# A change to a kernel

A Trainium2 kernel in Tile for eight cores. Each change is traced through the code before it is run; then its result is given, and at the end why.

## The inputs

From the reference program:

~~~python
kernel_name = 'mk_audio_tower_d1_tok_audfeat2048_r4_b63ad5'
~~~

The reference program's inputs, by name, type and shape, before any split over the cores:

~~~text
x: bfloat16 [128, 375, 64]
L0_tok_W: bfloat16 [1024, 512]
L0_tok_b: bfloat16 [512]
L0_tok_g1: bfloat16 [1024]
L0_tok_b1: bfloat16 [1024]
L0_tok_g2: bfloat16 [512]
L0_tok_b2: bfloat16 [512]
L0_attn_Wq: bfloat16 [512, 16, 128]
L0_attn_Wk: bfloat16 [512, 4, 128]
L0_attn_Wv: bfloat16 [512, 4, 128]
L0_attn_Wo: bfloat16 [2048, 512]
L0_ffn_gate_w: bfloat16 [512, 8]
L0_ffn_w1: bfloat16 [8, 512, 448]
L0_ffn_w2: bfloat16 [8, 448, 512]
L0_ffn_w3: bfloat16 [8, 512, 448]
L0_ffn_sw1: bfloat16 [512, 448]
L0_ffn_sw2: bfloat16 [448, 512]
L0_ffn_sw3: bfloat16 [512, 448]
L0_ffn_expert_bias: bfloat16 [8]
~~~

## The kernel

This version passes the check below.

~~~python
from contextlib import ExitStack
from concourse import mybir
from concourse.dve_ops import TENSOR_MUL_SAT
import concourse.bass as bass
from concourse.masks import make_identity
from concourse.replica_groups import get_cc_xor_peer_info
F32 = mybir.dt.float32
F32R = mybir.dt.float32r
F16 = mybir.dt.float16
I32 = mybir.dt.int32
ET = mybir.EngineType
BF = mybir.dt.bfloat16
ACT = mybir.ActivationFunctionType
ALU = mybir.AluOpType
AX = mybir.AxisListType
NB = 16
NP = 23
NT = NB * NP
TS = [(0, 128), (128, 128), (256, 112)]
H, G, D = 16, 4, 128
E, HID = 8, 448
KB = 1024
EW = 3584 + 2048
def input_shard_spec():
    return {"x": (("core_a", "core_b", "hbm"), None, None)}
def kernel(tc, ins, outs):
    nc = tc.nc
    out = outs[0]
    x = ins["x"]
    with tc.sbuf_pool(name="wexp", bufs=1) as o1, tc.sbuf_pool(name="ovB", bufs=1) as ob, \
         tc.sbuf_pool(name="ovC", bufs=1) as oc, \
         tc.sbuf_pool(name="wts", bufs=1) as wp, tc.sbuf_pool(name="act", bufs=1) as ap, \
         tc.sbuf_pool(name="tmp", bufs=2) as tp, tc.psum_pool(name="ps", bufs=1) as pp:
        nc.scalar.preload_act_table_set("natural_log_exp_and_others")
        ident = wp.tile([128, 128], BF, name="ident")
        make_identity(nc, ident[:])
        xt = [o1.tile([128, 1024], BF, name=f"xt{i}", offset=2 * KB * i) for i in range(3)]
        wtok = o1.tile([128, 8, 512], BF, name="wtok", offset=6 * KB)
        wr = o1.tile([128, 8, 512], F32R, name="wr", offset=14 * KB)
        xT = o1.tile([128, 8, NT], F32R, name="xT", offset=30 * KB)
        def load_x(q, i, row, b0, nb, p0, np_):
            src = x[b0:b0 + nb, p0 * 16:(p0 + np_) * 16, :].rearrange("b (p i) f -> b p (i f)", i=16)
            dst = xt[i][row:row + nb * np_, :]
            if nb == 1:
                q.dma_start(out=dst, in_=src[0])
            else:
                q.dma_start(out=dst.rearrange("(b p) f -> b p f", p=np_), in_=src)
        vecs = wp.tile([16, 128], BF, name="vecs")
        brow = wp.tile([1, 512], BF, name="brow")
        pieces = []
        for b in range(NB):
            t0 = b * NP
            while t0 < (b + 1) * NP:
                i = t0 // 128
                t1 = min((b + 1) * NP, (i + 1) * 128)
                pieces.append((i, t0 - i * 128, b, 1, t0 - b * NP, t1 - t0))
                t0 = t1
        nc.sync.dma_start(out=vecs[0:8, :], in_=ins["L0_tok_g1"].rearrange("(k p) -> k p", p=128))
        nc.scalar.dma_start(out=vecs[8:16, :], in_=ins["L0_tok_b1"].rearrange("(k p) -> k p", p=128))
        wsrc = ins["L0_tok_W"].rearrange("(k p) h -> p k h", p=128)
        qs = [nc.sync, nc.scalar]
        for j in range(4):
            load_x(qs[j % 2], *pieces[j])
        for j in range(4, 12):
            load_x(nc.gpsimd, *pieces[j])
        for j in range(4):
            (nc.scalar if j == 1 else nc.sync).dma_start(out=wtok[:, 2 * j:2 * j + 2, :], in_=wsrc[:, 2 * j:2 * j + 2, :])
        for j in range(12, len(pieces)):
            load_x(nc.sync, *pieces[j])
        nc.gpsimd.dma_start(out=brow[:], in_=ins["L0_tok_b"].rearrange("(o h) -> o h", o=1))
        bc = o1.tile([128, 2, 512], BF, name="bc", offset=42 * KB)
        for j, nm in enumerate(["L0_tok_g2", "L0_tok_b2"]):
            nc.sync.dma_start(out=bc[:, j, :], in_=ins[nm][:].partition_broadcast(128))
        ebias = wp.tile([128, 8], BF, name="ebias")
        nc.gpsimd.dma_start(out=ebias[:], in_=ins["L0_ffn_expert_bias"][:].partition_broadcast(128))
        wg = wp.tile([128, 4, 8], BF, name="wg")
        nc.gpsimd.dma_start(out=wg[:], in_=ins["L0_ffn_gate_w"].rearrange("(k p) e -> p k e", p=128))
        wk = ob.tile([128, 4, 512], BF, name="wk", offset=0)
        nc.sync.dma_start(out=wk[:], in_=ins["L0_attn_Wk"].rearrange("(k p) h d -> p k (h d)", p=128))
        wv = ob.tile([128, 4, 512], BF, name="wv", offset=4 * KB)
        nc.sync.dma_start(out=wv[:], in_=ins["L0_attn_Wv"].rearrange("(k p) h d -> p k (h d)", p=128))
        wq = [oc.tile([128, 4, 512], BF, name=f"wq{g}", offset=4 * g * KB) for g in range(G)]
        qsrc = ins["L0_attn_Wq"].rearrange("(k p) h d -> p k (h d)", p=128)
        for g in range(G):
            nc.sync.dma_start(out=wq[g][:], in_=qsrc[:, :, g * 512:(g + 1) * 512])
        wo = [ob.tile([128, 4, 512], BF, name=f"wo{g}", offset=(8 + 4 * g) * KB) for g in range(G)]
        osrc = ins["L0_attn_Wo"].rearrange("(h p) c -> p h c", p=128)
        for g in range(G):
            nc.sync.dma_start(out=wo[g][:], in_=osrc[:, 4 * g:4 * g + 4, :])
        def load_ffn(t, s1, s3, s2):
            a = t[:, 0:3584].rearrange("p (k c) -> p k c", k=4)
            c = t[:, 3584:EW].rearrange("p (k c) -> p k c", k=4)
            s1 = s1.rearrange("(k p) h -> p k h", p=128)
            s3 = s3.rearrange("(k p) h -> p k h", p=128)
            nc.sync.dma_start(out=a[:, :, 0:384], in_=s1[:, :, 0:384])
            nc.sync.dma_start(out=a[:, :, 512:896], in_=s3[:, :, 0:384])
            nc.sync.dma_start(out=a[:, :, 384:448], in_=s3[:, :, 384:448])
            nc.sync.dma_start(out=a[:, :, 448:512], in_=s1[:, :, 384:448])
            nc.sync.dma_start(out=c[:, 0:3, :], in_=s2[0:384, :].rearrange("(k p) c -> p k c", p=128))
            nc.sync.dma_start(out=c[0:64, 3, :], in_=s2[384:448, :])
        wsh = wp.tile([128, EW], BF, name="wsh")
        load_ffn(wsh[:], ins["L0_ffn_sw1"], ins["L0_ffn_sw3"], ins["L0_ffn_sw2"])
        identF = wp.tile([128, 128], F32, name="identF")
        nc.vector.tensor_copy(identF[:], ident[:])
        ones = wp.tile([128, 128], BF, name="ones")
        nc.vector.memset(ones[:], 1.0)
        eps6 = wp.tile([128, 1], F32, name="eps6")
        nc.vector.memset(eps6[:], 1e-6)
        eps5 = wp.tile([128, 1], F32, name="eps5")
        nc.vector.memset(eps5[:], 1e-5)
        lnsc = wp.tile([128, 1], F32, name="lnsc")
        nc.vector.memset(lnsc[:], -0.5 * 4.852030263919617)
        iota8 = wp.tile([128, 3, 8], F32, name="iota8")
        nc.gpsimd.iota(iota8[:], pattern=[[0, 3], [1, 8]], base=0, channel_multiplier=0,
                       allow_small_or_imprecise_dtypes=True)
        wgr = wp.tile([128, 4, 8], F32R, name="wgr")
        tri = wp.tile([128, 128], BF, name="tri")
        nc.gpsimd.memset(tri[:], 1.0)
        nc.gpsimd.affine_select(tri[:], tri[:], pattern=[[1, 128]], compare_op=ALU.is_gt, fill=0.0, base=0,
                                channel_multiplier=-1)
        ones8 = wp.tile([128, 8], F32, name="ones8")
        nc.vector.memset(ones8[:], 1.0)
        slotid = wp.tile([128, 6], F32, name="slotid")
        nc.gpsimd.iota(slotid[:], pattern=[[128, 6]], base=0, channel_multiplier=1, allow_small_or_imprecise_dtypes=True)
        rsel = wp.tile([2, 2, 128], F32R, name="rsel")
        nc.gpsimd.tensor_copy(rsel[:], identF[0:2, 0:2].unsqueeze(2).to_broadcast([2, 2, 128]))
        def rstd_of(var, eps, P, nm):
            r = tp.tile([128, 1], F32, name="rs_" + nm, tag="rstd", bufs=6)
            nc.scalar.activation(r[:P], var, ACT.Ln, bias=eps[:P])
            nc.scalar.activation(r[:P], r[:P], ACT.Exp, scale=-0.5)
            return r
        def stats(src_chunks, P):
            nch = len(src_chunks)
            st = tp.tile([128, nch, 6], F32, name="st", tag=f"st{nch}", bufs=3)
            for j, s in enumerate(src_chunks):
                nc.vector.bn_stats(st[:P, j, :], s)
            mv = tp.tile([128, 2], F32, name="mv", tag="mv", bufs=6)
            nc.vector.bn_aggr(mv[:P], st[:P])
            return mv
        def neg_mean_rstd(mv, r, P):
            nb = tp.tile([128, 1], F32, name="nb", tag="nb", bufs=4)
            nc.vector.tensor_scalar(nb[:P], mv[:P, 0:1], r[:P], -1.0, ALU.mult, ALU.mult)
            return nb
        h1 = [ap.tile([128, 512], F32, name=f"h1_{i}") for i in range(3)]
        OC = 16 * KB
        xqT = oc.tile([128, 4, NT], BF, name="xqT", offset=OC)
        xqP = oc.tile([128, 4, NB, 32], BF, name="xqP", offset=OC + 3 * KB)
        kT = oc.tile([128, G, NT], BF, name="kT", offset=OC + 7 * KB)
        vt = oc.tile([128, 4, 512], BF, name="vt", offset=OC + 10 * KB)
        PB = 55 * KB
        oT = oc.tile([128, H, NT], BF, name="oT", offset=OC + 14 * KB)
        gb = wp.tile([128, 16], F32, name="gb")
        gbr = o1.tile([128, 8, 128], BF, name="gbr", offset=49 * KB)
        nc.vector.memset(gbr[:], 0.0)
        pick1 = wp.tile([1, 128], BF, name="pick1")
        nc.vector.memset(pick1[:], 0.0)
        nc.vector.memset(pick1[:, 1:2], 1.0)
        cs = o1.tile([2, 512], F32R, name="cs", offset=47 * KB)
        mstack = ExitStack()
        mstack.enter_context(tc.manual_schedule(engines={ET.PE, ET.DVE, ET.Activation}))
        warm = o1.tile([128, 512], BF, name="warm", offset=60 * KB)
        nc.vector.memset(warm[:], 0.0)
        pwm = pp.tile([128, 512], F32, name="pwm", tag="mm", bufs=4)
        for j in range(10):
            nc.tensor.matmul(pwm[:], warm[:, 0:128], warm[:], start=True, stop=True)
        pv_ = pp.tile([128, 16], BF, name="pvec", tag="mm", bufs=4)
        nc.tensor.transpose(pv_[:], vecs[:], ident[0:16, 0:16])
        nc.vector.tensor_copy(gb[:], pv_[:])
        nc.vector.tensor_copy(gbr[:, :, 0:2], pv_[:].rearrange("p (t k) -> p k t", t=2))
        mx_, ep_ = {}, {}
        ptrs = {}
        def xt_t(i, q):
            t0, P = TS[i]
            ptr = pp.tile([128, 4, 128], BF, name="ptr", tag="mm", bufs=4)
            for k in range(4):
                nc.tensor.transpose(ptr[:, k, :P], xt[i][:P, (4 * q + k) * 128:(4 * q + k + 1) * 128], ident[:P, :P])
            ptrs[i, q] = ptr
        def xt_e(i, q):
            t0, P = TS[i]
            fn = nc.vector.tensor_copy if (i, q) == (0, 0) else nc.scalar.copy
            fn(xT[:, 4 * q:4 * q + 4, t0:t0 + P], ptrs[i, q][:, :, :P])
        def emit_stats(i):
            t0, P = TS[i]
            mv = stats([xt[i][:P, 0:512], xt[i][:P, 512:1024]], P)
            ms = tp.tile([128, 2], F32, name="ms", tag="ms", bufs=3)
            nc.vector.tensor_scalar_mul(ms[:P, 0:1], mv[:P, 0:1], -1.0)
            epb = tp.tile([128, 1], F32, name="epb", tag="epb", bufs=3)
            nc.vector.tensor_scalar(epb[:P], mv[:P, 1:2], 1e-6, 1e-6, ALU.add, ALU.mult)
            ep_[i] = epb
            mx_[i] = (ms, mv)
        def emit_std(i):
            t0, P = TS[i]
            ms, mv = mx_[i]
            nc.scalar.activation(ms[:P, 1:2], mv[:P, 1:2], ACT.Ln, bias=eps6[:P])
            nc.scalar.activation(ms[:P, 1:2], ms[:P, 1:2], ACT.Exp, scale=0.5)
            mx_[i] = ms
        def emit_al(i):
            t0, P = TS[i]
            pm = pp.tile([2, 128], F32, name="pm", tag="mm", bufs=4)
            nc.tensor.transpose(pm[:, :P], mx_[i][:P, :], identF[:P, :P])
            al = tp.tile([2, 128], F32R, name="al", tag="al", bufs=3)
            nc.vector.tensor_copy(al[:, :P], pm[:, :P])
            mx_[i] = al
        def conv(k):
            if k == 7:
                nc.gpsimd.tensor_scalar(wr[:, k, :], wtok[:, k, :], gb[:, k:k + 1], None, ALU.mult)
            elif k in (1, 3, 5):
                nc.vector.tensor_scalar_mul(wr[:, k, :], wtok[:, k, :], gb[:, k:k + 1])
            else:
                nc.scalar.activation(wr[:, k, :], wtok[:, k, :], ACT.Copy, scale=gb[:, k:k + 1])
        pcs = pp.tile([128, 512], F32, name="pcs", tag="S")
        pw = [pp.tile([128, 512], F32, name=f"ps{i}", tag=f"wo{i}") for i in range(3)]
        def mm_tok(i, k):
            t0, P = TS[i]
            nc.tensor.matmul(pw[i][:P], xT[:, k, t0:t0 + P], wr[:, k, :], start=(k == 0), stop=False)
        def aug(i):
            t0, P = TS[i]
            nc.tensor.matmul(pw[i][:P], mx_[i][:, :P], cs[:], start=False, stop=True)
        mvs, rr, xqs = {}, {}, {}
        def st_a(i):
            t0, P = TS[i]
            mv = stats([pw[i][:P]], P)
            r = tp.tile([128, 1], F32, name="rs_b", tag="rstd", bufs=6)
            nc.scalar.activation(r[:P], mv[:P, 1:2], ACT.Ln, bias=ep_[i][:P])
            nc.scalar.activation(r[:P], r[:P], ACT.Exp, scale=-0.5)
            mvs[i], rr[i] = mv, r
        hhs = {}
        pts = {}
        def st_h(i):
            t0, P = TS[i]
            hh = o1.tile([128, 512], F32, name=f"hh{i}", offset=(51 + 2 * i) * KB)
            nc.vector.scalar_tensor_tensor(hh[:P], pw[i][:P], mvs[i][:P, 0:1], bc[:P, 0, :], ALU.subtract, ALU.mult)
            hhs[i] = hh
        def st_g(i):
            t0, P = TS[i]
            nc.vector.scalar_tensor_tensor(h1[i][:P], hhs[i][:P], rr[i][:P], bc[:P, 1, :], ALU.mult, ALU.add)
        def st_c(i):
            t0, P = TS[i]
            mv = stats([h1[i][:P]], P)
            rr[i] = rstd_of(mv[:P, 1:2], eps5, P, "c")
            mvs[i] = mv
        def st_n(i):
            t0, P = TS[i]
            xq = o1.tile([128, 512], BF, name=f"xq{i}", offset=(57 + i) * KB)
            if i < 1:
                nb = neg_mean_rstd(mvs[i], rr[i], P)
                nc.scalar.activation(xq[:P], h1[i][:P], ACT.Identity, bias=nb[:P], scale=rr[i][:P])
            else:
                nc.vector.tensor_scalar(xq[:P], h1[i][:P], mvs[i][:P, 0:1], rr[i][:P], ALU.subtract, ALU.mult)
            pt2 = pp.tile([128, 4, 128], BF, name="pt2", tag="mm", bufs=4)
            for k in range(4):
                nc.tensor.transpose(pt2[:, k, :P], xq[:P, k * 128:(k + 1) * 128], ident[:P, :P])
            pts[i] = pt2
        def st_e(i):
            t0, P = TS[i]
            nc.scalar.copy(xqT[:, :, t0:t0 + P], pts[i][:, :, :P])
        h2 = h1
        xfT = oc.tile([128, 4, NT], BF, name="xfT", offset=0)
        xfB = oc.tile([128, 3, 512], BF, name="xfB", offset=9 * KB)
        xfR = oc.tile([128, 4, 384], F32R, name="xfR", offset=3 * KB)
        def mm_bank():
            return pp.tile([128, 512], F32, name="mmb", tag="mm", bufs=4)
        pso = [None] * 3
        def emit_res(i):
            t0, P = TS[i]
            pso[i] = pp.tile([128, 512], F32, name=f"pso{i}", tag=f"wo{i}", bufs=1)
            nc.tensor.matmul(pso[i][:P], identF[:P, :P], h1[i][:P], start=True, stop=False)
        def csum(k):
            nc.tensor.matmul(pcs[:], gbr[:, k, :], wtok[:, k, :], start=(k == 0), stop=False)
        warmb = pwm
        def idle(n):
            for _ in range(n):
                nc.tensor.matmul(warmb[:], warm[:, 0:128], warm[:], start=True, stop=True)
        for q in range(2):
            xt_t(0, q)
            xt_e(0, q)
        idle(4)
        conv(0)
        conv(1)
        emit_stats(0)
        conv(2)
        conv(3)
        for k in range(4):
            csum(k)
            mm_tok(0, k)
        emit_std(0)
        conv(4)
        conv(5)
        conv(6)
        conv(7)
        emit_stats(1)
        for k in range(4, 8):
            csum(k)
        emit_al(0)
        nc.tensor.matmul(pcs[:], pick1[:], brow[:], start=False, stop=True)
        nc.scalar.copy(cs[:], pcs[0:2, :])
        emit_std(1)
        emit_stats(2)
        for k in range(4, 8):
            mm_tok(0, k)
        aug(0)
        xt_t(1, 0)
        xt_e(1, 0)
        xt_t(1, 1)
        xt_e(1, 1)
        st_a(0)
        emit_al(1)
        xt_t(2, 0)
        xt_e(2, 0)
        mm_tok(1, 0)
        mm_tok(1, 1)
        xt_t(2, 1)
        xt_e(2, 1)
        st_h(0)
        emit_std(2)
        for k in range(2, 8):
            mm_tok(1, k)
        aug(1)
        st_g(0)
        for k in range(4):
            mm_tok(2, k)
        st_c(0)
        st_a(1)
        st_h(1)
        emit_al(2)
        for k in range(4, 8):
            mm_tok(2, k)
        aug(2)
        emit_res(0)
        st_n(0)
        st_g(1)
        st_c(1)
        emit_res(1)
        st_e(0)
        st_a(2)
        st_n(1)
        st_e(1)
        st_h(2)
        st_g(2)
        st_c(2)
        idle(2)
        nc.gpsimd.memset(xqP[:, :, :, NP:32], 0.0)
        ks = []
        pkb = [mm_bank() for _ in range(2)]
        KR = o1.tile([128, G, NT], BF, name="KR", offset=60 * KB)
        KSQ = o1.tile([128, G, NT], BF, name="KSQ", offset=63 * KB)
        ks = [(KR[:, g, :], KSQ[:, g, :]) for g in range(G)]
        def k_mm(g, dst, c0, c1):
            for k in range(4):
                nc.tensor.matmul(dst, wk[:, k, g * 128:(g + 1) * 128], xqT[:, k, c0:c1], start=(k == 0), stop=(k == 3))
        kp = [pkb[g // 2][:, 256 * (g % 2):256 * (g % 2) + 256] for g in range(G)]
        k_mm(0, kp[0], 0, 256)
        k_mm(1, kp[1], 0, 256)
        k_mm(2, kp[2], 0, 256)
        k_mm(3, kp[3], 0, 256)
        def bank(p):
            return p[:, 0:512].rearrange("p (g c) -> p g c", g=2)
        nc.scalar.copy(KR[:, 0:2, 0:256], bank(pkb[0]))
        nc.scalar.activation(KSQ[:, 0:2, 0:256], bank(pkb[0]), ACT.Square)
        st_n(2)
        nc.vector.tensor_copy(KR[:, 2:4, 0:256], bank(pkb[1]))
        nc.vector.tensor_mul(KSQ[:, 2:4, 0:256], KR[:, 2:4, 0:256], KR[:, 2:4, 0:256])
        st_e(2)
        nc.gpsimd.tensor_copy(xqP[:, :, :, 0:NP], xqT[:].rearrange("p k (b t) -> p k b t", t=NP))
        emit_res(2)
        pk2 = mm_bank()
        for g in range(G):
            k_mm(g, pk2[:, 112 * g:112 * g + 112], 256, NT)
        nc.vector.tensor_copy(KR[:, :, 256:NT], pk2[:, 0:448].rearrange("p (g c) -> p g c", g=4))
        nc.scalar.activation(KSQ[:, :, 256:NT], KR[:, :, 256:NT], ACT.Square)
        mstack.close()
        prob = [o1.tile([92, NB, 32], BF, name=f"prob{g}", offset=PB + g * KB) for g in range(G)]
        for g in range(G):
            nc.gpsimd.memset(prob[g][:], 0.0)
        wx = {}
        def load_expert(e):
            wx[e] = o1.tile([128, EW], BF, name=f"wx{e}", offset=11 * e * KB)
            nc.gpsimd.memset(wx[e][64:128, EW - 512:EW], 0.0)
            load_ffn(wx[e][:], ins["L0_ffn_w1"][e], ins["L0_ffn_w3"][e], ins["L0_ffn_w2"][e])
        for e in (6, 7, 0, 1, 2, 3, 4):
            load_expert(e)
        mstack = ExitStack()
        mstack.enter_context(tc.manual_schedule(engines={ET.PE, ET.DVE, ET.Activation}))
        rks = {}
        def k2a(g):
            kr, ksq = ks[g]
            pks = pp.tile([128, 512], F32, name="pks", tag="S", bufs=1)
            nc.tensor.matmul(pks[:, :NT], ones[:], ksq, start=True, stop=True)
            rk = tp.tile([128, NT], F32, name="rk", tag="rk", bufs=2)
            nc.scalar.activation(rk[:], pks[:, :NT], ACT.Ln, bias=eps6[:], scale=1.0 / 128)
            nc.scalar.activation(rk[:], rk[:], ACT.Exp, scale=-0.5)
            rks[g] = rk
        def k2b(g):
            nc.vector.tensor_mul(kT[:, g, :], ks[g][0], rks[g][:])
        def emit_v(bb):
            pvv = mm_bank()
            for k in range(4):
                nc.tensor.matmul(pvv[:], xqP[:, k, 4 * bb:4 * bb + 4, :], wv[:, k, :], start=(k == 0), stop=(k == 3))
            nc.scalar.copy(vt[:, bb, :], pvv[:])
        st_ = {}
        def emit_q(g, hh_):
            if hh_ == 0:
                st_["q", g] = (tp.tile([128, NB, 4, NP], BF, name="qT", tag="qT"),
                               tp.tile([128, NB, 4, NP], BF, name="qsq", tag="qsq"))
            qT, qsq = st_["q", g]
            pq = mm_bank()
            for k in range(4):
                nc.tensor.matmul(pq[:, :NT], wq[g][:, k, hh_ * 128:(hh_ + 1) * 128], xqT[:, k, :NT],
                                 start=(k == 0), stop=(k == 3))
            pqv = pq[:, :NT].rearrange("p (b t) -> p b t", t=NP)
            if hh_ == 0 or (g == 0 and hh_ == 2):
                nc.vector.tensor_copy(qT[:, :, hh_, :], pqv)
            else:
                nc.scalar.copy(qT[:, :, hh_, :], pqv)
        def emit_qsq(g):
            qT, qsq = st_["q", g]
            nc.vector.tensor_mul(qsq[:], qT[:], qT[:])
        def s_mm(g):
            qT, qsq = st_["q", g]
            pS = pp.tile([92, 512], F32, name="pS", tag="S", bufs=1)
            S = pS[:, 0:NT].rearrange("p (b t) -> p b t", t=NP)
            pr = pS[:, NT:NT + NB]
            for b in range(NB):
                nc.tensor.matmul(S[:, b, :], qT[:, b], kT[:, g, b * NP:(b + 1) * NP],
                                 start=True, stop=True)
            for b in range(NB):
                nc.tensor.matmul(pr[:, b:b + 1], qsq[:, b], ones[:, 0:1], start=True, stop=True)
            rq = tp.tile([92, NB], F32, name="rq", tag="rq")
            nc.scalar.activation(rq[:], pr, ACT.Ln, bias=eps6[:92], scale=1.0 / 128)
            nc.scalar.activation(rq[:], rq[:], ACT.Exp, bias=lnsc[:92], scale=-0.5)
            st_["S", g] = (S, rq)
        def s_max(g):
            S, rq = st_["S", g]
            mx = tp.tile([92, NB], F32, name="mx", tag="mx")
            nc.vector.reduce_max(mx[:], S, axis=AX.X)
            sc = tp.tile([92, NB, NP], F32, name="sc", tag="sc")
            nc.vector.tensor_sub(sc[:], S, mx[:].unsqueeze(2).to_broadcast([92, NB, NP]))
            st_["s", g] = sc
        def s_exp(g):
            sc, (S, rq) = st_["s", g], st_["S", g]
            nc.vector.tensor_mul(sc[:], sc[:], rq[:].unsqueeze(2).to_broadcast([92, NB, NP]))
            nc.scalar.activation(sc[:], sc[:], ACT.Exp)
        def emit_p(g):
            sc = st_["s", g]
            sm = tp.tile([92, NB], F32, name="sm", tag="sm")
            nc.vector.reduce_sum(sm[:], sc[:], axis=AX.X)
            nc.vector.reciprocal(sm[:], sm[:])
            nc.vector.tensor_mul(prob[g][:, :, 0:NP], sc[:], sm[:].unsqueeze(2).to_broadcast([92, NB, NP]))
        def emit_t(g):
            pT = pp.tile([128, 4, 92], BF, name="pT", tag="mm", bufs=4)
            for bb in range(4):
                nc.tensor.transpose(pT[:, bb, :], prob[g][:, 4 * bb:4 * bb + 4, :], ident[:92, :92])
            PT = tp.tile([128, 4, 92], BF, name="PT", tag="PT")
            nc.vector.tensor_copy(PT[:], pT[:])
            st_["t", g] = PT
        def emit_pv(g):
            PT = st_["t", g]
            for j in range(4):
                po = mm_bank()
                for bb in range(4):
                    nc.tensor.matmul(po[:, bb * 92:(bb + 1) * 92],
                                     vt[32 * j:32 * j + NP, bb, g * 128:(g + 1) * 128],
                                     PT[32 * j:32 * j + NP, bb, :], start=True, stop=True)
                dst = oT[:, 4 * g:4 * g + 4, :].rearrange("p h (bb j t) -> p j bb h t", j=4, t=NP)[:, j]
                src = po[:, :NT].rearrange("p (bb h t) -> p bb h t", h=4, t=NP)
                if j % 2:
                    nc.scalar.copy(dst, src)
                else:
                    nc.vector.tensor_copy(dst, src)
        nc.gpsimd.memset(xfB[96:128, 2, :], 0.0)
        def emit_wo(g, i):
            t0, P = TS[i]
            for h in range(4 * g, 4 * g + 4):
                nc.tensor.matmul(pso[i][:P], oT[:, h, t0:t0 + P], wo[g][:, h % 4, :], start=False, stop=(h == H - 1))
        emit_q(0, 0)
        emit_q(0, 1)
        k2a(0)
        emit_q(0, 2)
        k2b(0)
        k2a(1)
        emit_q(0, 3)
        emit_qsq(0)
        k2b(1)
        emit_v(0)
        k2a(2)
        emit_q(1, 0)
        k2b(2)
        emit_q(1, 1)
        k2a(3)
        emit_q(1, 2)
        k2b(3)
        emit_q(1, 3)
        s_mm(0)
        emit_v(1)
        s_max(0)
        emit_v(2)
        emit_qsq(1)
        s_exp(0)
        emit_v(3)
        emit_p(0)
        s_mm(1)
        emit_q(2, 0)
        s_max(1)
        emit_t(0)
        emit_q(2, 1)
        emit_q(2, 2)
        emit_pv(0)
        s_exp(1)
        emit_q(2, 3)
        emit_qsq(2)
        emit_q(3, 0)
        emit_p(1)
        emit_q(3, 1)
        s_mm(2)
        emit_q(3, 2)
        s_max(2)
        emit_t(1)
        emit_q(3, 3)
        emit_pv(1)
        emit_qsq(3)
        s_exp(2)
        emit_wo(0, 0)
        emit_p(2)
        s_mm(3)
        s_max(3)
        emit_wo(0, 1)
        s_exp(3)
        emit_wo(0, 2)
        emit_t(2)
        emit_wo(1, 0)
        emit_p(3)
        emit_pv(2)
        emit_wo(1, 1)
        emit_t(3)
        emit_wo(1, 2)
        emit_pv(3)
        load_expert(5)
        mine = oc.tile([128, 3, 512], BF, name="mine", offset=12 * KB)
        nc.gpsimd.memset(mine[96:128, 2, :], 0.0)
        every = ob.tile([128, 8, 3, 512], BF, name="every", offset=0)
        s12b = oc.tile([128, 2, NT], F16, name="s12b", offset=3 * KB)
        iota1 = oc.tile([128, NT], F16, name="iota1", offset=6 * KB)
        hS = oc.tile([128, 4, NT], BF, name="hS", offset=OC)
        slF = [oc.tile([128, 4, NT], BF, name=f"slF{i}", offset=OC + (3 + 3 * i) * KB) for i in range(2)]
        htF = [oc.tile([128, 4, NT], BF, name=f"htF{i}", offset=OC + (9 + 3 * i) * KB) for i in range(2)]
        yTc = [oc.tile([128, 3 * NT], BF, name=f"yTc{c}", offset=OC + 15 * KB + 6 * NT * c) for c in range(4)]
        nc.vector.tensor_copy(wgr[:], wg[:])
        mvs, rr, xfs = {}, {}, {}
        def ln_a(i):
            t0, P = TS[i]
            mvs[i] = stats([pso[i][:P]], P)
        def ln_r(i):
            t0, P = TS[i]
            rr[i] = rstd_of(mvs[i][:P, 1:2], eps5, P, "d")
        def ln_b(i):
            t0, P = TS[i]
            xf = tp.tile([128, 512], F32, name="xf", tag="hh", bufs=2)
            nc.vector.tensor_scalar(xf[:P], pso[i][:P], mvs[i][:P, 0:1], rr[i][:P], ALU.subtract, ALU.mult)
            nc.gpsimd.tensor_copy(xfB[:P, i, :], xf[:P])
            xfs[i] = xf
        ptx = {}
        def ln_t(i, pt2):
            t0, P = TS[i]
            p4 = pt2[:].rearrange("p (k t) -> p k t", k=4)
            for k in range(4):
                nc.tensor.transpose(p4[:, k, :P], xfs[i][:P, k * 128:(k + 1) * 128], identF[:P, :P])
            ptx[i] = p4[:, :, :P]
        def keep_warm(n, out):
            for _ in range(n):
                nc.tensor.matmul(out[:], ones[:], wsh[:, 0:512], start=True, stop=True)
        a_sh = wsh[:, 0:3584].rearrange("p (k c) -> p k c", k=4)
        SC = (0, 512, 128, 640, 256, 768, 384)
        def shared_mm(dsts, c0, c1, j0=0, j1=7):
            for j, d in list(enumerate(dsts))[j0:j1]:
                for k in range(4):
                    nc.tensor.matmul(d, a_sh[:, k, SC[j]:SC[j] + 128], xfT[:, k, c0:c1], start=(k == 0), stop=(k == 3))
        def shared_silu(dsts, c0, c1, ms=range(4)):
            for m in ms:
                pa = dsts[2 * m]
                if m < 3:
                    nc.scalar.activation(slF[0][:, m, c0:c1], pa, ACT.Silu)
                else:
                    nc.scalar.activation(slF[0][0:64, m, c0:c1], pa[64:128], ACT.Silu)
        def shared_mul(dsts, m, c0, c1):
            if m < 3:
                nc.vector.tensor_mul(hS[:, m, c0:c1], slF[0][:, m, c0:c1], dsts[2 * m + 1])
            else:
                nc.vector.tensor_mul(hS[0:64, m, c0:c1], slF[0][0:64, m, c0:c1], dsts[6][0:64])
        def logits(i):
            for k in range(4):
                nc.tensor.matmul(pl[:, i, :], xfR[:, k, i * 128:(i + 1) * 128], wgr[:, k, :], start=(k == 0), stop=(k == 3))
        emit_wo(2, 0)
        emit_wo(2, 1)
        emit_wo(3, 0)
        ln_a(0)
        ln_r(0)
        nc.scalar.copy(h2[0][:], pso[0][:])
        nc.gpsimd.memset(xfR[:, :, NT:384].bitcast(F32), 0.0)
        emit_wo(3, 1)
        ln_a(1)
        ln_r(1)
        ln_b(0)
        emit_wo(2, 2)
        emit_wo(3, 2)
        ln_b(1)
        ln_t(0, mm_bank())
        nc.scalar.copy(xfT[:, :, 0:128], ptx[0])
        ln_a(2)
        ln_t(1, mm_bank())
        nc.scalar.copy(xfT[:, :, 128:256], ptx[1])
        ln_r(2)
        ln_b(2)
        nc.scalar.copy(xfR[:, :, 0:128], ptx[0])
        nc.scalar.copy(xfR[:, :, 128:256], ptx[1])
        nc.scalar.copy(h2[1][:], pso[1][:])
        bk1b = [mm_bank() for _ in range(4)]
        bk1 = [bk1b[j // 2][:, 256 * (j % 2):256 * (j % 2) + 256] for j in range(7)]
        shared_mm([d[:, 0:128] for d in bk1], 0, 128, 0, 4)
        shared_mm([d[:, 128:256] for d in bk1], 128, 256, 0, 4)
        shared_silu(bk1, 0, 256, (0, 1))
        shared_mm(bk1, 0, 256, 4, 7)
        ln_t(2, pp.tile([128, 512], F32, name="pt2c", tag="wo0"))
        nc.vector.tensor_copy(xfR[:, :, 256:NT], ptx[2])
        shared_silu(bk1, 0, 256, (2, 3))
        nc.scalar.copy(xfT[:, :, 256:NT], ptx[2])
        for m in range(3):
            shared_mul(bk1, m, 0, 256)
        pl = pp.tile([128, 3, 8], F32, name="pl", tag="S")
        for i in range(3):
            logits(i)
        nc.gpsimd.iota(iota1[:], pattern=[[1, NT]], base=1, channel_multiplier=0, allow_small_or_imprecise_dtypes=True)
        bk2b = [pp.tile([128, 512], F32, name=f"bk2{t}", tag=f"wo{t}") for t in range(2)]
        bk2 = [bk2b[j // 4][:, 112 * (j % 4):112 * (j % 4) + 112] for j in range(7)]
        shared_mm(bk2, 256, NT)
        def sm_tile(nm, w=8):
            return tp.tile([128, 3, w], F32, name=nm, tag=nm, bufs=1)
        def b8(t):
            return t[:].to_broadcast([128, 3, 8])
        nm = sm_tile("nm", 1)
        nc.vector.tensor_reduce(nm[:], pl[:], axis=AX.X, op=ALU.max)
        se = sm_tile("se")
        ym = sm_tile("ym")
        nc.vector.scalar_tensor_tensor(ym[:], pl[:], -1.0, b8(nm), ALU.add, ALU.subtract)
        nc.scalar.activation(se[:], ym[:], ACT.Silu)
        nc.scalar.copy(h2[2][:112], pso[2][:112])
        shared_mul(bk1, 3, 0, 256)
        shared_silu(bk2, 256, NT)
        nc.vector.tensor_sub(ym[:], ym[:], se[:])
        nc.vector.reciprocal(ym[:], ym[:])
        nc.vector.tensor_mul(se[:], se[:], ym[:])
        ssum = sm_tile("ssum", 1)
        nc.vector.reduce_sum(ssum[:], se[:], axis=AX.X)
        nc.vector.reciprocal(ssum[:], ssum[:])
        nc.vector.tensor_mul(se[:], se[:], b8(ssum))
        sb_ = sm_tile("sb_")
        nc.vector.tensor_add(sb_[:], se[:], ebias[:].unsqueeze(1).to_broadcast([128, 3, 8]))
        mx8 = sm_tile("mx8")
        ix8 = tp.tile([128, 3, 8], mybir.dt.uint32, name="ix8", tag="ix8", bufs=1)
        for i in range(3):
            nc.vector.max(out=mx8[:, i, :], in_=sb_[:, i, :])
        for i in range(3):
            nc.vector.max_index(out=ix8[:, i, :], in_max=mx8[:, i, :], in_values=sb_[:, i, :])
        oh = tp.tile([128, 2, 3, 8], F32, name="oh", tag="oh", bufs=1)
        nc.vector.tensor_tensor(oh[:], iota8[:].unsqueeze(1).to_broadcast([128, 2, 3, 8]),
                                ix8[:, :, 0:2].rearrange("p i r -> p r i").unsqueeze(3).to_broadcast([128, 2, 3, 8]),
                                ALU.is_equal)
        picks = [oh[:, r] for r in range(2)]
        msk = tp.tile([128, 3, 8], BF, name="msk", tag="msk", bufs=1)
        nc.vector.tensor_add(msk[:], picks[0], picks[1])
        c_sh = wsh[:, 3584:EW].rearrange("p (k c) -> p k c", k=4)
        pys = {}
        def shared_out(i):
            t0, P = TS[i]
            if i == 1:
                py = mm_bank()
            else:
                py = pp.tile([128, 512], F32, name=f"pso_{i}", tag=("wo2", "", "wo0")[i])
            for k in range(4):
                hi = 64 if k == 3 else 128
                nc.tensor.matmul(py[:P], hS[0:hi, k, t0:t0 + P], c_sh[0:hi, k, :], start=(k == 0), stop=(k == 3))
            pys[i] = py
        def shared_add(i):
            t0, P = TS[i]
            nc.vector.tensor_add(h2[i][:P], pys[i][:P], h2[i][:P])
        shared_out(0)
        shared_out(1)
        for m in range(4):
            shared_mul(bk2, m, 256, NT)
        pos = pp.tile([128, 4, 8], F32, name="pos", tag="S")
        for i, (t0, P) in enumerate(TS):
            nc.tensor.matmul(pos[:, 3, :], ones[:P, :], msk[:P, i, :], start=(i == 0), stop=(i == 2))
        for i in range(3):
            for j in range(i + 1):
                Pj = TS[j][1]
                lt = tri if i == j else ones
                nc.tensor.matmul(pos[:, i, :], lt[:Pj, :], msk[:Pj, j, :], start=(j == 0), stop=(j == i))
        shared_out(2)
        ci = tp.tile([128, 16], I32, name="ci", tag="ci", bufs=1)
        nc.gpsimd.memset(ci[:], 0)
        tpos = sm_tile("tpos")
        nc.vector.scalar_tensor_tensor(tpos[:], pos[:, 0:3, :], 1.0, msk[:], ALU.add, ALU.mult)
        nc.vector.tensor_scalar(ci[:, 0:8], pos[:, 3, :], 1.0, None, ALU.max)
        ok = "counts of one core's 368 tokens"
        nvs, bvs = {}, {}
        def counts(et):
            return nc.values_load_multi_w_load_instructions(
                ci[0:1, 0:8], engines=(et,), min_val=1, max_val=NT, skip_runtime_bounds_check_because=ok)[1]
        def bases(et):
            return nc.values_load_multi_w_load_instructions(
                ci[0:1, 8:16], engines=(et,), min_val=0, max_val=2 * NT, skip_runtime_bounds_check_because=ok)[1]
        nvs[ET.PE] = counts(ET.PE)
        nvs[ET.Activation] = counts(ET.Activation)
        for e in range(E):
            nc.scalar.move_shape([nc.scalar.shape_register(e)], [[(1, nvs[ET.Activation][e])]])
        base = tp.tile([128, 8], F32, name="base", tag="base", bufs=1)
        nc.vector.tensor_tensor_scan(base[:], ones8[:], pos[:, 3, :], 0.0, ALU.mult, ALU.add)
        Ps, xss, hts = {}, {}, {}
        def emit_P(e):
            if e < 3:
                Pe, eng = tp.tile([128, 3, NT], BF, name="Pe", tag="hh", bufs=2), nc.vector
            else:
                Pe = wsh[:, 1104 * (e - 3):1104 * (e - 2)].rearrange("p (i n) -> p i n", i=3)
                eng = nc.gpsimd
            for i, (t0, P) in enumerate(TS):
                o_, i_ = Pe[:, i, :], iota1[:]
                if e in (1, 2):
                    o_, i_ = dyn(eng, o_, e), dyn(eng, i_, e)
                eng.tensor_scalar(o_, i_, tpos[:, i, e:e + 1], se[:, i, e:e + 1], ALU.is_equal, ALU.mult)
            Ps[e] = Pe
        def emit_gather(e, full=False):
            Pe = Ps[e]
            def dd(eng, a):
                return a if full else dyn(eng, a, e)
            xs = tp.tile([128, 4, NT], BF, name="xs", tag="qT")
            for c in range(4):
                if full:
                    pgx = pp.tile([128, 512], F32, name="pg0", tag="wo1") if c == 3 else mm_bank()
                elif e >= 2 and c == 3:
                    pgx = spare
                else:
                    pgx = mm_bank()
                for i, (t0, P) in enumerate(TS):
                    nc.tensor.matmul(dd(nc.tensor, pgx[:, :NT]), xfB[:, i, c * 128:(c + 1) * 128],
                                     dd(nc.tensor, Pe[:, i, :]), start=(i == 0), stop=(i == 2))
                nc.scalar.activation(dd(nc.scalar, xs[:, c, :]), dd(nc.scalar, pgx[:, :NT]), ACT.Copy)
            xss[e] = xs
        emit_P(0)
        nc.vector.tensor_copy(ci[:, 9:16], base[:, 0:7])
        nc.vector.tensor_sub(base[:], base[:], pos[:, 3, :])
        shared_add(1)
        bvs[ET.Activation] = bases(ET.Activation)
        emit_gather(0, True)
        nvs[ET.DVE], bvs[ET.DVE] = counts(ET.DVE), bases(ET.DVE)
        have = {(ET.Activation, e) for e in range(E)}
        def dyn(eng, a, e):
            if (eng.engine, e) not in have:
                have.add((eng.engine, e))
                eng.move_shape([eng.shape_register(e)], [[(1, nvs[eng.engine][e])]])
            return a.shape_from_register(eng.shape_register(e))
        emit_P(1)
        emit_gather(1)
        shared_add(0)
        shared_add(2)
        def emit_in(e, m):
            xs = xss[e]
            a = wx[e][:, 0:3584].rearrange("p (k c) -> p k c", k=4)
            sl = slF[e % 2]
            pa = mm_bank()
            cols = [(pa, m * 128)]
            if m < 3:
                pg = mm_bank()
                cols.append((pg, 512 + m * 128))
            for pw, c0 in cols:
                for k in range(4):
                    nc.tensor.matmul(dyn(nc.tensor, pw[:, :NT], e), a[:, k, c0:c0 + 128],
                                     dyn(nc.tensor, xs[:, k, :], e), start=(k == 0), stop=(k == 3))
            ht, big = htF[e % 2], 3.0e38
            r0 = 0 if m < 3 else 64
            R = 128 - r0
            gate = pg if m < 3 else pa
            nc.scalar.activation(dyn(nc.scalar, sl[0:R, m, :], e), dyn(nc.scalar, pa[r0:128, :NT], e), ACT.Silu)
            nc.vector.custom_op(TENSOR_MUL_SAT, out=dyn(nc.vector, ht[0:R, m, :], e), in0=dyn(nc.vector, sl[0:R, m, :], e),
                                in1=dyn(nc.vector, gate[0:R, :NT], e), s0=big, s1=-big)
            hts[e] = ht
        def emit_out(e, c):
            ht = hts[e]
            c2 = wx[e][:, 3584:EW].rearrange("p (k c) -> p k c", k=4)
            yb = spare if e == E - 1 and c == 0 else ytb[c % 3]
            for k in range(4):
                nc.tensor.matmul(dyn(nc.tensor, yb[:, :NT], e), c2[:, k, c * 128:(c + 1) * 128],
                                 dyn(nc.tensor, ht[:, k, :], e), start=(k == 0), stop=(k == 3))
            if c % 2:
                nc.vector.tensor_copy(yTc[c][:, bass.ds(bvs[ET.DVE][e], NT)], yb[:, :NT])
            else:
                nc.scalar.copy(yTc[c][:, bass.ds(bvs[ET.Activation][e], NT)], yb[:, :NT])
        ytb = [pp.tile([128, 512], F32, name=f"ytb{c}", tag=("wo0", "wo1", "wo2")[c]) for c in range(3)]
        spare = pp.tile([128, 512], F32, name="spare", tag="S")
        for t in ytb + [spare]:
            nc.vector.memset(t[:, 256:NT], 0.0)
        for t in htF:
            nc.gpsimd.memset(t[:], 0.0)
        mstack.close()
        PT = []
        def emit_slots():
            sa = sm_tile("sa")
            nc.vector.memset(sa[:], 0.0)
            for i, (t0, P) in enumerate(TS):
                nc.vector.tensor_add(sa[:P, i, :], pos[:P, i, :], base[:P])
            s12 = tp.tile([128, 2, 3], F32, name="s12", tag="s12", bufs=1)
            for r in range(2):
                nc.vector.tensor_mul(picks[r], picks[r], sa[:])
                nc.vector.reduce_sum(s12[:, r, :], picks[r], axis=AX.X)
            psT = pp.tile([2, NT], F32, name="psT", tag="mm", bufs=4)
            for i, (t0, P) in enumerate(TS):
                nc.tensor.transpose(psT[:, t0:t0 + P], s12[:P, :, i], identF[:P, :P])
            s12T = tp.tile([2, NT], F32R, name="s12T", tag="sc")
            nc.vector.tensor_copy(s12T[:], psT[:])
            for r in range(2):
                pb = mm_bank()
                nc.tensor.matmul(pb[:, :NT], rsel[:, r, :], s12T[:], start=True, stop=True)
                nc.vector.tensor_copy(s12b[:, r, :], pb[:, :NT])
        def emit_slot(s_):
                t1 = tp.tile([128, NT], BF, name="t1", tag="PTa", bufs=2)
                nc.vector.tensor_scalar(t1[:], s12b[:, 0, :], slotid[:, s_:s_ + 1], None, ALU.is_equal)
                t2 = tp.tile([128, NT], BF, name="t2", tag="PTb", bufs=6)
                nc.vector.tensor_scalar(t2[:], s12b[:, 1, :], slotid[:, s_:s_ + 1], None, ALU.is_equal)
                nc.vector.tensor_add(t2[:], t2[:], t1[:])
                PT.append(t2)
        for e in range(E):
            if e + 2 < E:
                emit_P(e + 2)
            emit_in(e, 0)
            emit_in(e, 1)
            if e >= 1:
                emit_out(e - 1, 0)
                emit_out(e - 1, 1)
            if 2 <= e < 5:
                emit_slot(2 * e - 4)
            emit_in(e, 2)
            emit_in(e, 3)
            if e >= 1:
                emit_out(e - 1, 2)
                emit_out(e - 1, 3)
            if 2 <= e < 5:
                emit_slot(2 * e - 3)
            if e == 0:
                emit_slots()
            if e + 2 < E:
                emit_gather(e + 2)
        for c in range(4):
            emit_out(E - 1, c)
        ysl = oc.tile([128, 2, 6, 256], BF, name="ysl", offset=0)
        SW = [128] * 5 + [2 * NT - 640]
        def to_slots(h, s0, n, eng):
            pt = pp.tile([128, 2, 256], BF, name="pty", tag="mm", bufs=4)
            w = SW[s0]
            for j in range(n):
                for c in range(2):
                    nc.tensor.transpose(pt[:w, j, c * 128:(c + 1) * 128],
                                        yTc[2 * h + c][:, (s0 + j) * 128:(s0 + j) * 128 + w], ident[:])
            if eng is nc.scalar:
                nc.scalar.copy(ysl[:w, h, s0:s0 + n], pt[:w, 0:n])
            else:
                nc.vector.tensor_copy(ysl[:w, h, s0:s0 + n], pt[:w, 0:n])
        def to_tokens(h, i):
            t0, P = TS[i]
            py = pp.tile([128, 512], F32, name="py", tag=("wo0", "wo1", "wo2", "S", "wo0", "wo1")[3 * h + i])
            for s_ in range(6):
                w = SW[s_]
                nc.tensor.matmul(py[:P, 0:256], PT[s_][:w, t0:t0 + P], ysl[:w, h, s_, :], start=(s_ == 0), stop=(s_ == 5))
            nc.vector.tensor_add(mine[:P, i, h * 256:(h + 1) * 256], py[:P, 0:256], h2[i][:P, h * 256:(h + 1) * 256])
        for h in range(2):
            if h == 0:
                to_slots(0, 0, 2, nc.vector)
                to_slots(0, 2, 2, nc.scalar)
                to_slots(0, 4, 1, nc.vector)
                to_slots(0, 5, 1, nc.scalar)
                to_tokens(0, 0)
                to_tokens(0, 1)
                to_slots(1, 0, 2, nc.vector)
                to_slots(1, 2, 2, nc.scalar)
                to_tokens(0, 2)
                to_slots(1, 4, 1, nc.vector)
                to_slots(1, 5, 1, nc.scalar)
            else:
                for i in range(3):
                    to_tokens(1, i)
        of = out.rearrange("(r b) p c -> r (b p) c", r=8)
        pieces = [(h, i) for h in range(2) for i in range(3)]
        with tc.collective(replica_groups=[list(range(8))], shared_outs=[every[:]], sems=6) as cc:
            for arm in tc.SwitchCoreId([ET.Pool, ET.SP]):
                rank = arm.logical % 8
                if rank != 0:
                    info = get_cc_xor_peer_info(arm.logical, rank, node_id_4=arm.node_id_4)
                    for j, (h, i) in enumerate(pieces):
                        cs = slice(h * 256, (h + 1) * 256)
                        cc.remote_dma(every[:, rank, i, cs], mine[:, i, cs], remote_sem=cc.sems[j],
                                      pid=info.peer_pid, routing_id=info.peer_routing_id,
                                      dma_engine_mask=info.peer_dma_mask)
                else:
                    cc.wait_entry_barrier(synchronizes=[every[:]])
                    need = sum(bin(get_cc_xor_peer_info(arm.logical + r, r, node_id_4=arm.node_id_4).peer_dma_mask).count("1")
                               for r in range(1, 8))
                    nc.sync.dma_start(out=of[0, 0:128, 0:256], in_=mine[:, 0, 0:256])
                    for j, (h, i) in enumerate(pieces):
                        cs = slice(h * 256, (h + 1) * 256)
                        t0, P = TS[i]
                        if j == 1:
                            nc.sync.dma_start(out=of[0, 128:256, 0:256], in_=mine[:, 1, 0:256])
                        if j == 2:
                            nc.sync.dma_start(out=of[0, 256:NT, 0:256], in_=mine[:NT - 256, 2, 0:256])
                        if j == 4:
                            nc.sync.dma_start(out=of[0, 0:256, 256:512].rearrange("(i p) c -> p i c", i=2), in_=mine[:, 0:2, 256:512])
                            nc.sync.dma_start(out=of[0, 256:NT, 256:512], in_=mine[:NT - 256, 2, 256:512])
                        cc.wait_inc(cc.sems[j], need, acquire=[every[:, :, i, cs]])
                        nc.sync.dma_start(out=of[1:8, t0:t0 + P, cs].rearrange("r p c -> p r c"), in_=every[:P, 1:8, i, cs])
~~~

## The check

Each version is built for the chip and then run in the instruction-level simulator with its race detector on. The run must end, and the outputs must be finite and agree with the reference within bounds. A version can fail by a data race, a semaphore race, a deadlock, NaN or inf, wrong values, a read of memory that it has not written, or a refusal by the build. The simulator fills memory that was never written with NaN and refuses most reads of bytes that still belong to an earlier tile. Tile gives a tile its slot at its first write; tiles of one tag take their slots in the order in which the code first writes them, while other ready work may be reordered; a deadlock over slots is found when the kernel is built.

## Change 1, to the kernel above

~~~diff
--- before.py
+++ after.py
@@ -789,17 +789,19 @@
             for k in range(4):
                 nc.tensor.matmul(dyn(nc.tensor, yb[:, :NT], e), c2[:, k, c * 128:(c + 1) * 128],
                                  dyn(nc.tensor, ht[:, k, :], e), start=(k == 0), stop=(k == 3))
+            ybs[e, c] = yb
+        ybs = {}
+        def emit_ev(e, c):
+            yb = ybs[e, c]
             if c % 2:
                 nc.vector.tensor_copy(yTc[c][:, bass.ds(bvs[ET.DVE][e], NT)], yb[:, :NT])
             else:
                 nc.scalar.copy(yTc[c][:, bass.ds(bvs[ET.Activation][e], NT)], yb[:, :NT])
         ytb = [pp.tile([128, 512], F32, name=f"ytb{c}", tag=("wo0", "wo1", "wo2")[c]) for c in range(3)]
-        spare = pp.tile([128, 512], F32, name="spare", tag="S")
-        for t in ytb + [spare]:
+        for t in ytb:
             nc.vector.memset(t[:, 256:NT], 0.0)
         for t in htF:
             nc.gpsimd.memset(t[:], 0.0)
-        mstack.close()
         PT = []
         def emit_slots():
             sa = sm_tile("sa")
@@ -810,11 +812,15 @@
             for r in range(2):
                 nc.vector.tensor_mul(picks[r], picks[r], sa[:])
                 nc.vector.reduce_sum(s12[:, r, :], picks[r], axis=AX.X)
+            return s12
+        def emit_slots2(s12):
             psT = pp.tile([2, NT], F32, name="psT", tag="mm", bufs=4)
             for i, (t0, P) in enumerate(TS):
                 nc.tensor.transpose(psT[:, t0:t0 + P], s12[:P, :, i], identF[:P, :P])
             s12T = tp.tile([2, NT], F32R, name="s12T", tag="sc")
             nc.vector.tensor_copy(s12T[:], psT[:])
+            return s12T
+        def emit_slots3(s12T):
             for r in range(2):
                 pb = mm_bank()
                 nc.tensor.matmul(pb[:, :NT], rsel[:, r, :], s12T[:], start=True, stop=True)
@@ -830,25 +836,37 @@
             if e + 2 < E:
                 emit_P(e + 2)
             emit_in(e, 0)
+            if e == 0:
+                s12 = emit_slots()
+                spare = pp.tile([128, 512], F32, name="spare", tag="S")
+                nc.vector.memset(spare[:, 256:NT], 0.0)
             emit_in(e, 1)
             if e >= 1:
                 emit_out(e - 1, 0)
                 emit_out(e - 1, 1)
+                emit_ev(e - 1, 0)
+                emit_ev(e - 1, 1)
+            if e == 0:
+                s12T = emit_slots2(s12)
+            emit_in(e, 2)
+            if e == 0:
+                emit_slots3(s12T)
+            emit_in(e, 3)
             if 2 <= e < 5:
                 emit_slot(2 * e - 4)
-            emit_in(e, 2)
-            emit_in(e, 3)
             if e >= 1:
                 emit_out(e - 1, 2)
                 emit_out(e - 1, 3)
+            if e + 2 < E:
+                emit_gather(e + 2)
+            if e >= 1:
+                emit_ev(e - 1, 2)
+                emit_ev(e - 1, 3)
             if 2 <= e < 5:
                 emit_slot(2 * e - 3)
-            if e == 0:
-                emit_slots()
-            if e + 2 < E:
-                emit_gather(e + 2)
         for c in range(4):
             emit_out(E - 1, c)
+            emit_ev(E - 1, c)
         ysl = oc.tile([128, 2, 6, 256], BF, name="ysl", offset=0)
         SW = [128] * 5 + [2 * NT - 640]
         def to_slots(h, s0, n, eng):
@@ -885,6 +903,7 @@
             else:
                 for i in range(3):
                     to_tokens(1, i)
+        mstack.close()
         of = out.rearrange("(r b) p c -> r (b p) c", r=8)
         pieces = [(h, i) for h in range(2) for i in range(3)]
         with tc.collective(replica_groups=[list(range(8))], shared_outs=[every[:]], sems=6) as cc:
~~~

### Trace

**1. Hunks in order.**
- `emit_out` loses its evacuation. It stores `ybs[e, c] = yb`, and a new `emit_ev(e, c)` does the copy to `yTc[c]`.
- `spare` (tag "S") leaves the block of memsets. `ytb` (tags wo0, wo1, wo2) keeps its memsets.
- The first `mstack.close()` there goes away, so PE, DVE and Activation stay in written order through the experts and the tail.
- `emit_slots` splits in three: `s12` (DVE), then `psT`/`s12T` (tags "mm", "sc"), then two `mm_bank` broadcasts into `s12b`.
- The expert loop is reordered, and `spare` is made at e=0 after `emit_slots`.
- The last loop adds `emit_ev(E - 1, c)`. `mstack.close()` moves to just before the collective.

**2. Names.** `ybs = {}` is set after `def emit_out`, but the first call is at e=1. `spare` is read in `emit_gather` under `e >= 2 and c == 3`, and in `emit_out` under `e == E - 1 and c == 0`. Gathers 0 and 1 precede the loop and take `pg0` or `mm_bank()`. Gather 2 comes at the end of trip e=0, after `spare = pp.tile(...)`. `s12` and `s12T` are set and used only in trip 0. Every name is bound before its use.

**3. Tag "S", one slot.** Is `pos` still live when `spare` is first written? The readers of `pos` are the `tpos`, `ci`, scan and `tensor_sub` lines, all earlier, and `nc.vector.tensor_add(sa[:P, i, :], pos[:P, i, :], base[:P])` inside `emit_slots`. The new text has `s12 = emit_slots()` and then `nc.vector.memset(spare[:, 256:NT], 0.0)`. Under a fixed DVE order the old placement would have put the memset ahead of those reads. The new placement puts it behind them, so the slot is free by the time the memset is reached.

**4. Tag "mm", four slots, under fixed order.** A cycle would need a tile whose last reader is written after the first write of the tile four places later. Trip 0: `emit_in(0,0)` makes pa, pg; `emit_in(0,1)` pa, pg; `emit_slots2` psT; `emit_in(0,2)` pa, pg; `emit_slots3` pb, pb; `emit_in(0,3)` pa; gather 2 makes three banks. Each helper writes its readers before the next helper begins: Silu and `TENSOR_MUL_SAT` for pa/pg, `tensor_copy(s12T[:], psT[:])` for psT, one copy per pb, one activation per pgx. Deferred evacuations hold no "mm" tile, because `yb` is `ytb` or `spare`. No later reader holds a slot, so written order satisfies all slot waits.

**5. The delayed evacuations against `ytb` reuse.** `ytb[c % 3]` maps c=0,1,2,3 to 0,1,2,0. Trip e=1: `emit_out(0,0)` writes ytb0, `emit_out(0,1)` ytb1, then both are evacuated. `emit_out(0,2)` writes ytb2 and `emit_out(0,3)` writes ytb0, whose reader `emit_ev(0,0)` is already written. Gather 3 follows, then `emit_ev(0,2)` and `emit_ev(0,3)`. Trip e=2 writes ytb0 again after `emit_ev(0,3)`. Trip e=7 does the same with expert 6. In the last loop c=0 uses spare, c=1,2,3 use ytb1, ytb2, ytb0, each evacuated at once. No bank is overwritten before its copy, and Tile adds the cross-engine waits for these dependencies.

**6. Overwriting order in `yTc`.** Each copy writes 368 columns from the expert's base, so expert e+1 must land after e to replace e's excess. For every c the calls come in order e=0 to 7, and one engine serves each c (DVE odd, Activation even). The delay does not cross experts: `emit_ev(e-1, 3)` ends trip e, and `emit_ev(e, 3)` ends trip e+1.

**7. Stale columns of spare.** In `emit_out(7, 0)` the matmul writes only the expert's count of columns, and the copy reads 368. Does moving the memset lose initialisation? It still covers 256 to 367 before the first gather into spare. Columns below 256 are treated the same way as in the passing text: no write to spare or use of it disappears, and the S slot's earlier occupants are the same `pks`, `pS`, `pl` and `pos`. Nothing about what the copy sees changes.

**8. Operand buffers.** `xs` (tag "qT", default two buffers): gather e+2 replaces `xss[e]`, whose last read is `emit_in(e, 3)`, written before. `slF`/`htF[e % 2]`: `emit_in(e+1)` overwrites expert e-1's `ht`, and `emit_out(e-1, 3)` is in trip e. `Pe` (tag "hh", two): `emit_P(2)` takes Pe0's slot after gather 0. From e=3 the gpsimd writes slices of `wsh`, whose last PE reader is `shared_out(2)`, earlier. All point backward.

**9. Slots for tokens.** `emit_slot` runs at e=2,3,4 with indices 0/1, 2/3, 4/5, so `PT` stays in order; PTb has six buffers and six live tiles. `s12b` is written by `emit_slots3` in trip 0, before trip 2. `s12T` takes an "sc" slot whose attention tile finished at `emit_p`.

**10. The tail under fixed order.** `to_slots` writes `pt` then copies, and `to_tokens(0, 0)` follows all four h=0 `to_slots` calls, which fill slots 0 to 5. h=1 slots are complete before the else branch. `py` takes wo0, wo1, wo2, S, wo0, wo1; ytb and spare end with `emit_ev(7, c)`, and each `py` is read by its `tensor_add` directly. `ysl` is 2·6·256·2 = 6144 bytes at offset 0, ending exactly where `iota1` begins; overlapped `s12b` is last read in trip 4.

**11. Registers and non-fixed engines.** `counts` and `bases` for Activation and DVE, and PE counts, are loaded before the loop; on PE and DVE `dyn` still issues `move_shape` before first use per expert. The gpsimd work (`htF` memsets, `emit_P` from 3, `load_expert(5)`) needs only earlier compute, so it cannot close a cycle. New operands are legal: the moved memset is a 4-byte DVE write to PSUM, and the Trainium skill's PSUM page permits that.

**12. Forecast.** No fault survived. The riskiest point is `spare` taking the slot of `pos` under fixed DVE order, closed by `s12 = emit_slots()` standing ahead of the memset. Next is the late copy of ytb0, closed by `emit_ev(e - 1, 0)` preceding `emit_out(e - 1, 3)`. The version is expected to pass.

Verdict before the run: it passes the check (chance of passing: 88 in 100).

### Result

The version passed the check.

## Why change 1 passed

A near version deadlocked:

~~~text
concourse.bass_interp.DeadlockException: Deadlock detected!
Tile spare_1509 (needed by I-1513, InstMemset from kernel.py::803) is waiting for a slot of tag 'S' of pool 'ps' (bufs=1); all of that tag's slots are held by pos_1314.
If the tiles on a line above must be live at the same time, raise bufs= for their tag or give some of them another tag.
Core 0, ins I-1518, InstRegisterMove from kernel.py::758 deadlocked waiting for instruction I-1513, InstMemset from kernel.py::803 to start in instruction I-1518
Core 0, ins I-1519, InstMoveShape from kernel.py::758 deadlocked waiting for instruction I-1518, InstRegisterMove from kernel.py::758 to start in instruction I-1519
[cut]
~~~

From that version to this one:

~~~diff
--- before.py
+++ after.py
@@ -799,6 +799,5 @@
                 nc.scalar.copy(yTc[c][:, bass.ds(bvs[ET.Activation][e], NT)], yb[:, :NT])
         ytb = [pp.tile([128, 512], F32, name=f"ytb{c}", tag=("wo0", "wo1", "wo2")[c]) for c in range(3)]
-        spare = pp.tile([128, 512], F32, name="spare", tag="S")
-        for t in ytb + [spare]:
+        for t in ytb:
             nc.vector.memset(t[:, 256:NT], 0.0)
         for t in htF:
@@ -840,4 +839,6 @@
             if e == 0:
                 s12 = emit_slots()
+                spare = pp.tile([128, 512], F32, name="spare", tag="S")
+                nc.vector.memset(spare[:, 256:NT], 0.0)
             emit_in(e, 1)
             if e >= 1:
~~~

Tag "S" of pool "ps" has one slot, and `pos` keeps it until its last reader, `nc.vector.tensor_add(sa[:P, i, :], pos[:P, i, :], base[:P])` in `emit_slots`. The change removes the `mstack.close()` that stood before the expert loop, so DVE keeps its written order there too. `spare` must therefore be first written after that reader. It is: `s12 = emit_slots()` stands before `nc.vector.memset(spare[:, 256:NT], 0.0)`, and the first use of `spare`, in `emit_gather(2)`, comes later in the same trip.

The near version kept `spare` in `for t in ytb + [spare]:`, ahead of the loop. Its message says that spare_1509, needed by the memset I-1513, waits for a slot held by pos_1314. Later instructions such as I-1518 wait for I-1513 to start. The reads that would free `pos` are written later on the same ordered DVE, so the cycle closes. The rule comes from the message and the stated slot behaviour.

The original had the early memset as well. There `mstack.close()` followed it before `emit_slots`, so those reads were outside the fixed order and likely could be scheduled first.

The deferred copies are also safe: `emit_ev(e - 1, 0)` is written before `emit_out(e - 1, 3)` reuses the bank of `ytb[0]`.

On a chip. No chip run of this version is shown, and a pass in the simulator leaves that open.

The trace in hindsight. No conclusion of a step is false, but at least two details are. Step 7's list of earlier occupants of tag "S" leaves out `pcs`, and in trips 2 to 4 `emit_slot(2 * e - 3)` follows `emit_ev(e - 1, 3)`, which step 6 says ends the trip; neither touches the result. Step 3 decided it: it found that in a fixed DVE order the old placement puts the memset of `spare` before the last reads of `pos`, which is exactly the near version's deadlock, and it found the line that closes it. The recounts hold: three "mm" banks in gather 2, `ytb` indices 0, 1, 2, 0, six PTb buffers for six live tiles, and 2·6·256·2 = 6144 bytes for `ysl`. The pass settles, at the build, the slot order of steps 4 and 10 and, in the simulator, the `ytb` reuse of step 5 and the column order of step 6.

To carry over. When a change extends a fixed engine order over code that was free before, check for each one-slot tag that the last reader of the old tile is written before the first write of the new one.
